# A change to a kernel

A Trainium2 kernel in raw Bass. Each change is traced through the code before it is run; then its result is given, and at the end why.

## The inputs

From the reference program:

~~~python
kernel_name = 'mk_early_fusion_d1_tok_img768_r4_9bf861'
~~~

The reference program's inputs, by name, type and shape:

~~~text
x: float32 [64, 3, 224, 224]
txt: float32 [64, 128, 192]
L0_tok_ln_w: float32 [768]
L0_tok_ln_b: float32 [768]
L0_tok_W: float32 [768, 192]
L0_tok_b: float32 [192]
L0_tok_pos_emd: float32 [1, 196, 192]
L0_attn_A_log: float32 [192, 16]
L0_attn_W_bc: float32 [32, 192]
L0_attn_b_bc: float32 [32]
L0_attn_W_1: float32 [1, 192]
L0_attn_b_1: float32 [1]
L0_attn_W_d: float32 [192, 1]
L0_attn_b_d: float32 [192]
L0_ffn_Wg: float32 [128, 192]
L0_ffn_e_bias: float32 [128]
L0_ffn_W_gate_up: float32 [128, 192, 928]
L0_ffn_W_down: float32 [128, 464, 192]
L0_ffn_Wsg: float32 [192, 928]
L0_ffn_Wsu: float32 [192, 928]
L0_ffn_Wsd: float32 [928, 192]
~~~

## The kernel

This version passes the check below. Parts that the changes do not touch are left out, as marked.

~~~python
from contextlib import ExitStack
import concourse.bass as bass
from concourse import mybir
F32 = mybir.dt.float32
BF16 = mybir.dt.bfloat16
U32 = mybir.dt.uint32
ALU = mybir.AluOpType
ACT = mybir.ActivationFunctionType
AX = mybir.AxisListType
B, L, D, N = 64, 324, 192, 16
IMG, TXT = 196, 128
PATCH, PC = 768, 6
ROWS = (98, 98, 128)
OFF = (0, 98, 196)
PAIRS = B // 2
T_ALL = B * L
LO, HI = 128, D - 128
E, CAP, TOPK = 128, 192, 6
HID, HC = 464, 116
NF = HID // HC
SHID = 928
NJ = SHID // HC
HALF = CAP // 2
SCALE = 2.5
EPS = 1e-5
BIG = 3.0e38
XW = D + 2
class Turn:
    def __init__(self, v, p, h):
        self.v, self.p, self.h = v, p, h
    @classmethod
    def fixed(cls, n):
        return cls(n, n % 2, n // 2)
    def plus(self, k):
        return Turn(self.v + k, (self.p + k) % 2, self.h + (self.p + k) // 2)
def wait(eng, sem, value):
    if not (isinstance(value, int) and value <= 0):
        eng.wait_ge(sem, value)
def schedule(engine):
    at = []
    def put(piece, lag, k, **steps):
        if engine in steps:
            at.append((steps[engine], len(at), (piece, lag, k)))
    for n in range(N):
        b, lag = 2 * (n - 2) + 1, 0
        if b < 0:
            b, lag = b + 32, -1
        put("fill_b", lag, n, pe=b, act=b + 1, pool=b + 2)
        d, lag = (2 * n - 1.5, 0) if n else (30.5, -1)
        put("decay", lag, n, act=d + 0.3)
        put("scan", 0, n, dve=2 * n)
        put("fill_c", 0, n, pe=2 * n, dve=2 * n + 1.2, pool=2 * n + 2)
    for k in range(3):
        put("down_a", 3, k, pe=0.1 + 2 * k)
        put("down", 3, k, pe=1.1 + 2 * k, dve=2.1 + 2 * k)
        put("store_out", 3, k, sp=2.6 + 2 * k)
        put("resid", 1, k, pe=4.9 + 1.8 * k, dve=5.7 + 1.8 * k)
        put("x2_turn", 1, k, pe=15.2 + 1.1 * k, act=16.2 + 1.1 * k)
        put("x1_turn", -1, k, pe=18.2 + 1.1 * k, act=19.2 + 1.1 * k)
        put("step_size", -1, k, pe=25.2 + k, act=26.2 + k)
    put("load_x", -2, 0, sp=1.5)
    put("load_txt", -1, 0, sp=14)
    put("ln2_stats", 1, 0, dve=10.3, act=11.3)
    put("ln2_apply", 1, 0, dve=12.3, act=13)
    put("emb_scale", -1, 0, dve=11.1)
    put("ln1_stats", -1, 0, dve=12.4, act=13.4)
    put("ln1_apply", -1, 0, dve=14.4, act=15.4)
    for k in range(2):
        put("gate", 1, k, pe=22.1 + k, act=23.3 + k)
        put("emb_a", -2, k, pe=8.5 + 6 * k, act=7.5 + 5.2 * k)
# ... lines 71 to 87 left out
SCHEDULE = {engine: schedule(engine) for engine in ("pe", "act", "dve", "pool", "sp")}
WORK, SUMS = 0, 1
BANK = {"resid": WORK, "x2_turn": WORK, "gate": WORK, "count": WORK, "x1_turn": WORK, "bc_values": WORK, "step_size": WORK, "find": WORK,
        "down": SUMS, "emb": SUMS}
FIRST_BODY, LOOP_FROM, LOOP_TO, LAST_BODY = -2, 3, 29, PAIRS + 2
def pieces(engine, i):
    return [x for x in SCHEDULE[engine] if (PAIRS - 1 if x[0] in ("find_a", "find") else 0) <= i - x[1] < PAIRS]
def bank_uses(i):
    return [sum(BANK.get(kind) == bank for kind, _, _ in pieces("pe", i)) for bank in (WORK, SUMS)]
def use_number(i, before):
    def use(piece, k, ago=0):
        bank = BANK[piece]
        same = [(x[0], x[2]) for x in pieces("pe", i - ago) if BANK.get(x[0]) == bank]
        return before[bank] - (len(same) if ago else 0) + same.index((piece, k)) + 1
    return use
def run_bodies(eng, engine, body):
    before = [0, 0]
# ... lines 105 to 107 left out
        before = add(bank_uses(i), 1)
# ... lines 109 to 114 left out
    before = add(steady, LOOP_TO - LOOP_FROM)
    for i in range(LOOP_TO, LAST_BODY + 1):
        body(Turn.fixed(i), pieces(engine, i), use_number(i, before))
        before = add(bank_uses(i), 1)
def build(nc, a, out):
    dram_x = nc.dram_tensor("token_rows", (T_ALL + CAP, XW), F32).ap()
    dram_cnt = nc.dram_tensor("running_counts", (E * B, L), F32).ap()
    with ExitStack() as outer:
        ident = outer.enter_context(nc.sbuf_tensor("ident", [128, 128], F32))
        found = tuple(outer.enter_context(nc.sbuf_tensor(name, [HALF, 2, E], F32)) for name in ("base", "row"))
        with ExitStack() as ctx:
            phase1(nc, ctx, a, out, dram_x, dram_cnt, ident, found)
        with ExitStack() as ctx:
            phase2(nc, ctx, a, out, dram_x, dram_cnt, ident, found)
class Buffers:
    def __init__(self, nc, ctx, ident, found):
        sb = lambda name, shape, dt=F32: ctx.enter_context(nc.sbuf_tensor(name, shape, dt))
# ... lines 132 to 151 left out
        self.ws_d = sb("ws_d", [HC, NJ, D])
        two = lambda name, shape, dt=F32, n=2: [sb(f"{name}{p}", shape, dt) for p in range(n)]
        self.x_in = sb("x_in", [128, 2, PC, IMG])
        self.x_sq = sb("x_sq", [128, PC, IMG])
        self.emb = sb("emb", [ROWS[0], 2, 2, 196])
        self.h = two("h", [128, 2, 3, D])
        self.h2 = two("h2_", [128, 2, 3, D])
        self.xn = sb("xn", [128, 2, 3, LO])
        self.xm = two("xm", [128, 3, 2, HI])
        self.x2 = sb("x2", [128, 2, 3, XW])
        self.moments = two("moments", [128, 6, 6])
        self.mean_var = two("mean_var", [128, 6, 2])
        self.xf = sb("xf", [128, 3, L])
        self.x2f = two("x2f", [128, 3, L])
        self.delta = two("delta", [128, 3, L])
        self.du = two("du", [128, 3, L])
        self.soft = sb("soft", [128, 3, L])
        self.bcv = sb("bcv", [32, 3, L])[:]
        self.mid_part = sb("mid_part", [32, 3, L], BF16)
        self.parts = two("parts", [96, 3, L], BF16)
        self.decay = two("decay", [128, 3, L])
        self.b_wide = two("b_wide", [128, 3, L])
        self.state = two("state", [128, 3, L], n=4)
        self.y = two("y", [128, 3, L])
        self.th = sb("th", [HC, 2, L])
        self.ag = sb("ag", [HC, 2, L])
        self.inter = sb("inter", [HC, NJ, 2, L])
        self.gt = sb("gt", [128, 6, E])
        self.ch = sb("ch", [128, 6, E])
        self.mask = sb("mask", [128, 6, E], BF16)
        self.top8 = sb("top8", [128, 6, 8])
        self.stat = sb("stat", [128, 3, 6, 6])
        self.cnt = sb("cnt", [E, 2 * L])
        self.run = sb("run", [E, 1])
        self.ps = ctx.enter_context(nc.psum_tensor("ps", [128, 8, 512], F32))
def prepare(nc, ctx, a, out, dram_x, b):
    sem = lambda name: ctx.enter_context(nc.semaphore(name))
    counted, filled, made, loaded, prepared = sem("counted"), sem("filled"), sem("made"), sem("loaded"), sem("prepared")
    mean_full, bias_full, a_exp, padded = sem("mean_full"), sem("bias_full"), sem("a_exp"), sem("padded")
    with ExitStack() as tmp:
        sb = lambda name, shape, dt=F32: tmp.enter_context(nc.sbuf_tensor(name, shape, dt))
# ... lines 193 to 199 left out
        zero_tiles = [b.ident[:], b.ident_bf[:], b.pick[:], b.wbc[:], b.wg[:, 1:3], b.ws_g[:, 1:3], b.ws_u[:, 1:3], b.zeros[:],
                      b.gt[:], b.x2[:, :, :, D:XW], b.run[:], b.stat[:], b.block_of[:], *(t[:, :, 0:2, :] for t in (*b.h, *b.h2)),
                      *(t[:, :, 0:1] for t in b.decay)]
        loads = [
            (w_raw, a["w_tok"]), (ln_w, a["ln_w"]), (ln_b, a["ln_b"]), (b_tok, a["b_tok"].broadcast_to([ROWS[0], D])),
# ... lines 205 to 227 left out
        with nc.Block() as block:
            @block.gpsimd
            def _(pool):
                nc.gpsimd.iota(slot_int, [[1, CAP]], base=0, channel_multiplier=0).then_inc(counted, 1)
                nc.gpsimd.iota(lane_int, [[0, 1]], base=0, channel_multiplier=B).then_inc(counted, 1)
                pool.wait_ge(filled, len(zero_tiles))
                for tile in (b.ident, b.ident_bf):
                    nc.gpsimd.affine_select(out=tile[:], in_=tile[:], compare_op=ALU.not_equal, fill=1.0, base=0,
                                            pattern=[[-1, 128]], channel_multiplier=1).then_inc(made, 1)
                for part in range(3):
                    pool.wait_ge(made, 2 + part)
                    rows = b.pick[32 * part:32 * part + 32, :]
                    nc.gpsimd.affine_select(out=rows, in_=rows, compare_op=ALU.not_equal, fill=1.0, base=0,
                                            pattern=[[-1, 32]], channel_multiplier=1).then_inc(made, 1)
                pool.wait_ge(made, 5)
            @block.sync
            def _(sp):
                sp.wait_ge(filled, len(zero_tiles))
                for to, source in loads[0::2]:
                    sp.dma_start(to, source).then_inc(loaded, 16)
                for k in range(2):
                    rows = slice(T_ALL + HALF * k, T_ALL + HALF * k + HALF)
                    sp.dma_start(dram_x[rows], b.zeros[0:HALF, 0:XW]).then_inc(padded, 16)
                    sp.dma_start(out[rows], b.zeros[0:HALF, 0:D]).then_inc(padded, 16)
                sp.wait_ge(padded, 64)
            @block.vector
            def _(dve):
                done = [0]
                def step(ins):
                    done[0] += 1
                    ins.then_inc(prepared, 1)
                    dve.wait_ge(prepared, done[0])
# ... lines 260 to 268 left out
                for c in range(PC):
                    step(nc.vector.tensor_scalar(b.w_tok[:, c, 0:D], w_raw[:, c, :], ln_w[:, c:c + 1], None, ALU.mult))
                for c in range(PC):
                    step(nc.vector.tensor_scalar(b.xf[:].rearrange("p a b -> p (a b)")[:, 128 * c:128 * c + 128],
                                                 b.ones[:], ln_b[:, c:c + 1], None, ALU.mult))
                dve.wait_ge(mean_full, 1)
                step(nc.vector.tensor_tensor(b.w_tok[:, :, 0:D], b.w_tok[:, :, 0:D],
# ... lines 276 to 284 left out
                dve.wait_ge(a_exp, 1)
                step(nc.vector.tensor_scalar(b.a_neg[:], b.a_neg[:], -1.0, None, ALU.mult))
                step(nc.vector.scalar_tensor_tensor(b.bd[:], b.wd[:], b1, b.bd[:], ALU.mult, ALU.add))
                step(nc.vector.tensor_scalar(b.ws_d[:], b.ws_d[:], 0.5, None, ALU.mult))
            @block.scalar
            def _(act):
                act.wait_ge(filled, len(zero_tiles))
                for to, source in loads[1::2]:
                    act.dma_start(to, source).then_inc(loaded, 16)
                act.wait_ge(loaded, 16 * len(loads))
                nc.scalar.activation(b.a_neg[:], b.a_neg[:], ACT.Exp).then_inc(a_exp, 1)
            @block.tensor
            def _(pe):
                pe.wait_ge(prepared, 3 + PC)
                for c in range(PC):
                    mm = nc.tensor.matmul(b.ps[:, 0, 0:D], mean_w, b.w_tok[:, c, 0:D], start=(c == 0), stop=(c == PC - 1))
                mm.then_inc(mean_full, 1)
                pe.wait_ge(prepared, 3 + 2 * PC)
                for c in range(PC):
                    wide = b.xf[:].rearrange("p a b -> p (a b)")[:, 128 * c:128 * c + ROWS[0]]
                    mm = nc.tensor.matmul(b.ps[0:ROWS[0], 1, 0:D], wide, w_raw[:, c, :], start=(c == 0), stop=(c == PC - 1))
                mm.then_inc(bias_full, 1)
def phase1(nc, ctx, a, out, dram_x, dram_cnt, ident, found):
    b = Buffers(nc, ctx, ident, found)
    prepare(nc, ctx, a, out, dram_x, b)
    sem = lambda name: ctx.enter_context(nc.semaphore(name))
    ps, stat = b.ps, b.stat
    flat = ps[:].rearrange("p b c -> p (b c)")
    b_bank, c_bank = 0, 2 * 512
    gu_ps = ps[0:HC, 4:6, 0:L]
    work, sums = ps[:, 6, :], ps[:, 7, :]
    x_loaded, sq_ready, sq_used = sem("x_loaded"), sem("sq_ready"), sem("sq_used")
    txt_loaded = [sem(f"txt_loaded{p}") for p in range(2)]
    work_full, work_free = sem("work_full"), sem("work_free")
    sums_full, sums_free = sem("sums_full"), sem("sums_free")
    emb_var, emb_log, emb_r0, emb_done = sem("emb_var"), sem("emb_log"), sem("emb_r0"), sem("emb_done")
    ln_var = [sem(f"ln{k}_var") for k in (1, 2)]
    ln_log = [sem(f"ln{k}_log") for k in (1, 2)]
    ln_r0 = [sem(f"ln{k}_r0") for k in (1, 2)]
    ln_scale = [sem(f"ln{k}_scale") for k in (1, 2)]
    ln_done = [sem(f"ln{k}_done") for k in (1, 2)]
    parts_ready = sem("parts_ready")
    soft_abs, soft_exp, soft_ready, du_ready = sem("soft_abs"), sem("soft_exp"), sem("soft_ready"), sem("du_ready")
    decay_ready, scan_done = sem("decay_ready"), sem("scan_done")
    b_full, b_copied, input_ready = sem("b_full"), sem("b_copied"), sem("input_ready")
    c_full, c_used, y_added = sem("c_full"), sem("c_used"), sem("y_added")
    resid_done = sem("resid_done")
    mask_ready, factor_ready, cnt_ready = sem("mask_ready"), sem("factor_ready"), sem("cnt_ready")
    block_step, find_ready = sem("block_step"), sem("find_ready")
    g_full, th_ready, g_used = sem("g_full"), sem("th_ready"), sem("g_used")
    u_full, inter_ready, out_ready = sem("u_full"), sem("inter_ready"), sem("out_ready")
    out_stored = [[sem(f"out_stored{p}{k}") for k in range(3)] for p in range(2)]
    rows_stored, cnt_stored = sem("rows_stored"), sem("cnt_stored")
    waited = sem("waited")
    LINKS = {"emb": 7, "ln1": 5, "ln2": 5, "bc": 4, "soft": 1, "choose": 5, "weigh": 4}
    chains = {k: sem(f"chain_{k}") for k in LINKS}
    class Chain:
        def __init__(self, eng, name, t, start=0):
            self.eng, self.sem, self.base, self.n = eng, chains[name], LINKS[name] * t.v, start
        def __call__(self, ins, alone=False):
            self.n += 1
            ins.then_inc(self.sem, 1)
            self.eng.wait_ge(self.sem, self.base + self.n)
            if alone:
                self.eng.sem_inc(waited, 1)
    def token_rows(dram, t, k):
        return dram[bass.ds(t.v * (2 * L), 2 * L)].rearrange("(b r) d -> r b d", b=2)[OFF[k]:OFF[k] + ROWS[k]]
    with nc.Block() as block:
        @block.sync
        def _(sp):
            def body(i, todo, use):
                for kind, lag, k in todo:
                    t = i.plus(-lag)
                    if kind == "load_x":
                        wait(sp, emb_var, t.v)
                        sp.dma_start(b.x_in[:], a["x"][bass.ds(t.v * 2, 2)].rearrange("b p c t -> p b c t")).then_inc(x_loaded, 16)
                    elif kind == "load_txt":
                        wait(sp, resid_done, t.v - 1)
                        sp.dma_start(b.h[t.p][:, :, 2, :], a["txt"][bass.ds(t.v * 2, 2)].rearrange("b r d -> r b d")).then_inc(txt_loaded[t.p], 16)
                    elif kind == "store_out":
                        sp.wait_ge(sums_free, use("down", k))
                        sp.dma_start(token_rows(out, t, k), b.h2[t.p][0:ROWS[k], :, k, :]).then_inc(out_stored[t.p][k], 16)
                    elif kind == "store_mid":
                        sp.wait_ge(factor_ready, t.v + 1)
                        for c in range(3):
                            sp.dma_start(token_rows(dram_x, t, c), b.x2[0:ROWS[c], :, c, :]).then_inc(rows_stored, 16)
                        sp.wait_ge(cnt_ready, t.v + 1)
                        sp.dma_start(dram_cnt.rearrange("(e b) l -> e b l", e=E)[:, bass.ds(t.v * 2, 2), :],
                                     b.cnt[:].rearrange("e (b l) -> e b l", b=2)).then_inc(cnt_stored, 16)
            run_bodies(sp, "sp", body)
            for p in range(2):
                for k in range(3):
                    sp.wait_ge(out_stored[p][k], 16 * PAIRS // 2)
            sp.wait_ge(rows_stored, 48 * PAIRS)
            sp.wait_ge(cnt_stored, 16 * PAIRS)
        @block.gpsimd
        def _(pool):
            def body(i, todo, use):
                for kind, lag, n in todo:
                    t = i.plus(-lag)
                    if kind == "fill_b":
                        if n == 0:
                            pool.wait_ge(du_ready, t.v + 1)
                        pool.wait_ge(b_copied, N * t.v + n + 1)
                        wait(pool, y_added, 15 * t.v + (max(n - 4, 1) if n >= 4 else n - 3))
                        nc.gpsimd.tensor_tensor(b.state[n % 4][:], b.du[t.p][:], b.b_wide[n % 2][:], ALU.mult).then_inc(input_ready, 1)
                    elif kind == "fill_c" and n > 0:
                        pool.wait_ge(c_used, N * t.v + n + 1)
                        y = b.y[t.p][:]
                        if n == 1:
                            wait(pool, resid_done, t.v - 1)
                            nc.gpsimd.tensor_tensor(y, b.state[0][:], b.state[1][:], ALU.add).then_inc(y_added, 1)
                        else:
                            pool.wait_ge(y_added, 15 * t.v + n - 1)
                            nc.gpsimd.tensor_tensor(y, y, b.state[n % 4][:], ALU.add).then_inc(y_added, 1)
            run_bodies(pool, "pool", body)
        @block.scalar
        def _(act):
            def rsqrt_guess(m, rows, cols, var_sem, log_sem, out_sem, t):
                act.wait_ge(var_sem, t.v + 1)
                nc.scalar.activation(stat[0:rows, m, 5, 0:cols], stat[0:rows, m, 4, 0:cols], ACT.Ln).then_inc(log_sem, 1)
                act.wait_ge(log_sem, t.v + 1)
                nc.scalar.activation(stat[0:rows, m, 5, 0:cols], stat[0:rows, m, 5, 0:cols], ACT.Exp, scale=-0.5).then_inc(out_sem, 1)
            def body(i, todo, use):
                for kind, lag, k in todo:
                    t = i.plus(-lag)
                    if kind == "decay":
                        if k == 0:
                            act.wait_ge(du_ready, t.v + 1)
                        wait(act, scan_done, N * t.v + k - 1)
                        to = b.decay[k % 2]
                        nc.scalar.activation(to[:, 0:2, 1:L], b.delta[t.p][:, 0:2, 1:L], ACT.Exp, scale=b.a_neg[:, 0, k:k + 1])
                        nc.scalar.activation(to[:, 2, 1:L], b.delta[t.p][:, 2, 1:L], ACT.Exp, scale=b.a_neg[:, 1, k:k + 1]).then_inc(decay_ready, 1)
                    elif kind == "fill_b":
                        act.wait_ge(b_full, N * t.v + k + 1)
                        wait(act, input_ready, N * t.v + k - 1)
                        nc.scalar.activation(b.b_wide[k % 2][:].rearrange("p a t -> p (a t)"), flat[:, b_bank:b_bank + 3 * L], ACT.Copy).then_inc(b_copied, 1)
                    elif kind == "emb_a":
                        act.wait_ge(x_loaded, 16 * t.v + 16)
                        wait(act, sq_used, 2 * t.v + k)
                        nc.scalar.activation(b.x_sq[:], b.x_in[:, k], ACT.Square).then_inc(sq_ready, 1)
                    elif kind == "emb":
                        act.wait_ge(sums_full, use(kind, k))
                        if k == 0:
                            wait(act, emb_done, t.v)
                        nc.scalar.activation(b.emb[:, k].rearrange("p a b -> p (a b)"), sums[0:ROWS[0], 0:392], ACT.Copy).then_inc(sums_free, 1)
                    elif kind == "emb_stats":
                        rsqrt_guess(0, ROWS[0], 4, emb_var, emb_log, emb_r0, t)
                    elif kind in ("ln1_stats", "ln2_stats"):
                        m = int(kind[2]) - 1
                        rsqrt_guess(m + 1, 128, 6, ln_var[m], ln_log[m], ln_r0[m], t)
                    elif kind in ("ln1_apply", "ln2_apply"):
                        m = int(kind[2]) - 1
                        act.wait_ge(ln_scale[m], t.v + 1)
                        if m == 0:
                            wait(act, du_ready, t.v)
                            source, to, width = b.h[t.p], b.xn, LO
                        else:
                            wait(act, cnt_ready, t.v)
                            wait(act, rows_stored, 48 * t.v)
# ... lines 445 to 452 left out
                    elif kind == "x1_turn":
                        act.wait_ge(work_full, use(kind, k))
                        if k == 0:
                            wait(act, du_ready, t.v)
                        nc.scalar.activation(b.xf[:, k, :], work[:, 0:L], ACT.Copy).then_inc(work_free, 1)
                    elif kind == "x2_turn":
                        act.wait_ge(work_full, use(kind, k))
                        if k == 0:
                            wait(act, u_full, 2 * NJ * (t.v - 1))
                        nc.scalar.activation(b.x2f[t.p][:, k, :], work[:, 0:L], ACT.Copy).then_inc(work_free, 1)
                    elif kind == "bc_values":
                        act.wait_ge(work_full, use(kind, k))
                        wait(act, parts_ready, t.v)
                        nc.scalar.activation(b.bcv[:, 0, :], work[0:32, 0:L], ACT.Identity, bias=b.bc_bias[:, 0:1])
                        nc.scalar.activation(b.bcv[:, 1, :], work[32:64, 0:L], ACT.Identity, bias=b.bc_bias[:, 1:2])
                        nc.scalar.activation(b.bcv[:, 2, :], work[64:96, 0:L], ACT.Copy).then_inc(work_free, 1)
                    elif kind == "step_size":
                        col = 1 if k == 2 else 0
                        act.wait_ge(work_full, use(kind, k))
                        if k == 0:
                            wait(act, du_ready, t.v)
                            wait(act, decay_ready, N * (t.v - 1))
                        scale, bias = b.wd[:, col:col + 1], b.bd[:, col:col + 1]
# ... lines 476 to 486 left out
                        nc.scalar.activation(b.gt[0:98, 3 * k:3 * k + 2, :], work[0:98, 0:256].rearrange("p (k e) -> p k e", k=2), ACT.Tanh, scale=0.5)
                        nc.scalar.activation(b.gt[:, 3 * k + 2, :], work[:, 256:384], ACT.Tanh, scale=0.5).then_inc(work_free, 1)
                    elif kind == "up_g":
                        act.wait_ge(g_full, 2 * NJ * t.v + k + 1)
                        wait(act, g_used, 2 * NJ * t.v + k - 1)
                        nc.scalar.activation(b.th[:, k % 2], gu_ps[:, k % 2], ACT.Tanh, scale=0.5).then_inc(th_ready, 1)
            run_bodies(act, "act", body)
        @block.vector
        def _(dve):
            def newton(m, rows, cols, link):
                s = stat[0:rows, m, :, 0:cols]
                link(nc.vector.tensor_tensor(s[:, 0, :], s[:, 5, :], s[:, 5, :], ALU.mult))
                link(nc.vector.scalar_tensor_tensor(s[:, 1, :], s[:, 0, :], -0.5, s[:, 4, :], ALU.mult, ALU.mult))
                link(nc.vector.scalar_tensor_tensor(s[:, 3, :], s[:, 1, :], 1.5, s[:, 5, :], ALU.add, ALU.mult))
                return s[:, 3, :]
            def body(i, todo, use):
                for kind, lag, k in todo:
                    t = i.plus(-lag)
                    if kind == "scan":
                        dve.wait_ge(decay_ready, N * t.v + k + 1)
                        dve.wait_ge(input_ready, N * t.v + k + 1)
                        s = b.state[k % 4][:].rearrange("p a t -> p (a t)")
                        nc.vector.tensor_tensor_scan(s, b.decay[k % 2][:].rearrange("p a t -> p (a t)"), s, 0.0,
                                                     ALU.mult, ALU.add).then_inc(scan_done, 1)
                    elif kind == "fill_c":
                        dve.wait_ge(c_full, N * t.v + k + 1)
                        dve.wait_ge(scan_done, N * t.v + k + 1)
                        s = b.state[k % 4][:].rearrange("p a t -> p (a t)")
                        nc.vector.tensor_tensor(s, s, flat[:, c_bank:c_bank + 3 * L], ALU.mult).then_inc(c_used, 1)
                    elif kind == "down":
                        dve.wait_ge(sums_full, use(kind, k))
                        r, to = ROWS[k], b.h2[t.p]
                        ins = nc.vector.tensor_tensor(to[0:r, :, k, :], to[0:r, :, k, :], sums[0:r, 0:2 * D].rearrange("p (b d) -> p b d", b=2), ALU.add)
                        ins.then_inc(sums_free, 1)
                        if k == 2:
                            dve.wait_ge(sums_free, use(kind, k))
                            nc.vector.memset(stat[0:1, 0, 2, 4:5], 0.0).then_inc(out_ready, 1)
                    elif kind == "resid":
                        dve.wait_ge(work_full, use(kind, k))
                        wait(dve, out_stored[t.p][k], 16 * t.h)
                        r = ROWS[k]
                        nc.vector.tensor_tensor(b.h2[t.p][0:r, :, k, 0:LO], b.h[t.p][0:r, :, k, 0:LO],
                                                work[0:r, 0:2 * LO].rearrange("p (b d) -> p b d", b=2), ALU.add)
                        nc.vector.tensor_tensor(b.h2[t.p][0:r, :, k, LO:D], b.h[t.p][0:r, :, k, LO:D],
                                                work[0:r, 2 * LO:2 * LO + 2 * HI].rearrange("p (b d) -> p b d", b=2), ALU.add).then_inc(work_free, 1)
                        if k == 2:
                            dve.wait_ge(work_free, use(kind, k))
                            nc.vector.memset(stat[0:1, 0, 2, 5:6], 0.0).then_inc(resid_done, 1)
                    elif kind == "emb_stats":
# ... lines 536 to 538 left out
                        s = stat[0:ROWS[0], 0, :, 0:4]
                        link(nc.vector.tensor_scalar(s[:, 0, :], col(D), 1.0 / PATCH, None, ALU.mult))
                        link(nc.vector.tensor_tensor(s[:, 1, :], s[:, 0, :], s[:, 0, :], ALU.mult))
                        link(nc.vector.scalar_tensor_tensor(s[:, 2, :], col(D + 2), 1.0 / PATCH, s[:, 1, :], ALU.mult, ALU.subtract))
                        nc.vector.tensor_scalar(s[:, 4, :], s[:, 2, :], 0.0, EPS, ALU.max, ALU.add).then_inc(emb_var, 1)
                    elif kind == "emb_scale":
                        dve.wait_ge(emb_r0, t.v + 1)
# ... lines 546 to 548 left out
                        to = b.h[t.p][0:ROWS[0], :, 0:2, :]
                        link(nc.vector.tensor_tensor(to, b.emb[:, :, :, 0:D], r, ALU.mult))
                        nc.vector.tensor_tensor(to, to, b.pos[:].unsqueeze(1).broadcast_to([ROWS[0], 2, 2, D]), ALU.add).then_inc(emb_done, 1)
                    elif kind in ("ln1_stats", "ln2_stats"):
                        m = int(kind[2]) - 1
                        if m == 0:
                            dve.wait_ge(emb_done, t.v + 1)
                            dve.wait_ge(txt_loaded[t.p], 16 * t.h + 16)
                            source = b.h[t.p]
                        else:
                            dve.wait_ge(resid_done, t.v + 1)
                            source = b.h2[t.p]
# ... lines 561 to 569 left out
                    elif kind in ("ln1_apply", "ln2_apply"):
# ... lines 571 to 573 left out
                        r = newton(m + 1, 128, 6, link)
                        nc.vector.scalar_tensor_tensor(stat[:, m + 1, 2, :], b.mean_var[m][:, :, 0], -1.0, r, ALU.mult, ALU.mult).then_inc(ln_scale[m], 1)
                    elif kind == "bc_values":
                        dve.wait_ge(work_free, use(kind, k))
                        wait(dve, c_full, N * (t.v - 1))
                        p, v = b.parts[t.p], b.bcv
                        link = Chain(dve, "bc", t)
# ... lines 581 to 586 left out
                    elif kind == "softplus":
                        dve.wait_ge(soft_ready, t.v + 1)
                        dve.wait_ge(work_free, use("step_size", 2))
                        wait(dve, input_ready, N * (t.v - 1))
                        link = Chain(dve, "soft", t)
                        link(nc.vector.tensor_tensor(b.delta[t.p][:], b.delta[t.p][:], b.soft[:], ALU.add))
                        nc.vector.tensor_tensor(b.du[t.p][:], b.delta[t.p][:], b.xf[:], ALU.mult).then_inc(du_ready, 1)
                    elif kind == "choose":
                        link = Chain(dve, "choose", t, (0, 2, 4)[k])
# ... lines 596 to 610 left out
                    elif kind == "weigh":
                        link = Chain(dve, "weigh", t, (0, 1)[k])
                        den = b.top8[:, :, 0]
                        if k == 0:
                            dve.wait_ge(mask_ready, t.v + 1)
                            link(nc.vector.tensor_tensor(b.ch[:], b.gt[:], b.mask[:], ALU.mult))
                        else:
                            link(nc.vector.tensor_reduce(den, b.ch[:], AX.X, ALU.add))
                            link(nc.vector.tensor_scalar(den, den, 1e-20, None, ALU.add))
                            link(nc.vector.reciprocal(b.top8[:, :, 1], den))
                            nc.vector.tensor_scalar(b.x2[:, :, :, D], b.top8[:, :, 1].rearrange("p (b k) -> p b k", b=2), SCALE / 4, None, ALU.mult).then_inc(factor_ready, 1)
                    elif kind == "count":
                        dve.wait_ge(work_full, use(kind, k))
# ... lines 624 to 638 left out
                    elif kind == "find":
                        dve.wait_ge(work_full, use(kind, k))
                        nc.vector.tensor_scalar(b.base[:], work[0:HALF, 0:2 * E].rearrange("p (q e) -> p q e", q=2), float(L), None, ALU.mult)
                        nc.vector.tensor_copy(b.row[:], work[0:HALF, 2 * E:4 * E].rearrange("p (q e) -> p q e", q=2)).then_inc(work_free, 1)
                    elif kind == "up_g":
                        dve.wait_ge(th_ready, 2 * NJ * t.v + k + 1)
                        wait(dve, inter_ready, 2 * NJ * t.v + k - 1)
                        nc.vector.scalar_tensor_tensor(b.ag[:, k % 2], b.th[:, k % 2], 1.0, gu_ps[:, k % 2], ALU.add, ALU.mult).then_inc(g_used, 1)
                    elif kind == "up_u":
                        dve.wait_ge(u_full, 2 * NJ * t.v + k + 1)
                        dve.wait_ge(g_used, 2 * NJ * t.v + k + 1)
                        if k == 0:
                            wait(dve, out_ready, t.v)
                        nc.vector.tensor_tensor(b.inter[:, k // 2, k % 2], b.ag[:, k % 2], gu_ps[:, k % 2], ALU.mult).then_inc(inter_ready, 1)
            run_bodies(dve, "dve", body)
        @block.tensor
        def _(pe):
            def up(weights, t, k):
                q, to, cols = k % 2, gu_ps[:, k % 2, :], slice(HC * (k // 2), HC * (k // 2) + HC)
                nc.tensor.matmul(to, weights[:, 0, cols], b.x2f[t.p][:, q, :], start=True, stop=False)
                return nc.tensor.matmul(to, weights[:, 1 + q, cols], b.x2f[t.p][:, 2, :], start=False, stop=True)
            def spread(t, n, c, bank):
                rhs, edge = b.parts[t.p][:, c, :], 512 - L
                row = lambda q: b.pick[:, 16 * q + n:16 * q + n + 1].broadcast_to([96, 128])
                to = lambda first, last: flat[:, bank + first:bank + last]
                nc.tensor.matmul(to(0, L), row(0), rhs, start=True, stop=True)
                nc.tensor.matmul(to(L, 512), row(1), rhs[:, 0:edge], start=True, stop=True)
                nc.tensor.matmul(to(512, 2 * L), row(1), rhs[:, edge:L], start=True, stop=True)
                return nc.tensor.matmul(to(2 * L, 3 * L), b.pick2[:, n, :], rhs, start=True, stop=True)
            def body(i, todo, use):
                for kind, lag, k in todo:
                    t = i.plus(-lag)
                    if BANK.get(kind) == WORK:
                        wait(pe, work_free, use(kind, k) - 1)
                    elif kind in ("down_a", "emb_a"):
                        wait(pe, sums_free, use(kind[:-2], k) - 1)
                    if kind == "fill_b":
                        if k == 0:
                            pe.wait_ge(parts_ready, t.v + 1)
                        wait(pe, b_copied, N * t.v + k)
                        spread(t, k, 0, b_bank).then_inc(b_full, 1)
                    elif kind == "fill_c":
                        wait(pe, c_used, N * t.v + k)
                        spread(t, k, 1, c_bank).then_inc(c_full, 1)
                    elif kind in ("down_a", "down"):
                        pe.wait_ge(inter_ready, 2 * NJ * (t.v + 1))
                        q = 0 if kind == "down_a" else 1
                        for j in range(NJ):
                            mm = nc.tensor.matmul(sums[0:ROWS[k], D * q:D * q + D], b.inter[:, j, q, OFF[k]:OFF[k] + ROWS[k]], b.ws_d[:, j, :],
                                                  start=(j == 0), stop=(j == NJ - 1))
                        if q == 1:
                            mm.then_inc(sums_full, 1)
                    elif kind == "resid":
                        pe.wait_ge(y_added, 15 * (t.v + 1))
                        for q in range(3):
                            mm = nc.tensor.transpose(work[0:ROWS[k], 128 * q:128 * q + 128], b.y[t.p][:, q, OFF[k]:OFF[k] + ROWS[k]], b.ident[:])
                        mm.then_inc(work_full, 1)
                    elif kind in ("x1_turn", "x2_turn"):
                        m = int(kind[1]) - 1
                        pe.wait_ge(ln_done[m], t.v + 1)
                        x = (b.xn, b.x2)[m]
                        for c in range(3):
                            r = ROWS[c]
                            source = x[0:r, k, c, 0:LO] if k < 2 else b.xm[m][0:r, c].rearrange("p b d -> p (b d)")
                            mm = nc.tensor.transpose(work[:, OFF[c]:OFF[c] + r], source, b.ident[0:r, 0:r])
                        mm.then_inc(work_full, 1)
# ... lines 705 to 724 left out
                    elif kind in ("emb_a", "emb"):
                        pe.wait_ge(sq_ready, 2 * t.v + k + 1)
                        c = 0 if kind == "emb_a" else 1
                        at = slice(98 * c, 98 * c + 98)
                        for f in range(PC):
# ... lines 730 to 753 left out
EXPERT_ORDER = [
# ... lines 755 to 757 left out
E_FIRST, E_FROM, E_TO, E_LAST = -3, 3, 125, E
def run_experts(eng, body):
    def todo(i):
        return [x for x in EXPERT_ORDER if 0 <= i - x[1] < E]
    for i in range(E_FIRST, E_FROM):
        body(Turn.fixed(i), todo(i))
    with eng.Fori(0, (E_TO - E_FROM) // 2) as r:
        for q in range(2):
            start = Turn.fixed(E_FROM + q)
            body(Turn(start.v + 2 * r, start.p, start.h + r), EXPERT_ORDER)
    for i in range(E_TO, E_LAST + 1):
        body(Turn.fixed(i), todo(i))
def phase2(nc, ctx, a, out, dram_x, dram_cnt, ident, found):
    sb = lambda name, shape, dt=F32: ctx.enter_context(nc.sbuf_tensor(name, shape, dt))
    sem = lambda name: ctx.enter_context(nc.semaphore(name))
    KC = D // 2
# ... lines 774 to 776 left out
    two = lambda name, shape, dt=F32: [sb(f"{name}{p}", shape, dt) for p in range(2)]
# ... lines 778 to 791 left out
    ps = ctx.enter_context(nc.psum_tensor("e_ps", [128, 8, 512], F32))
    g_ps, u_ps = ps[0:HC, 0:2, 0:2 * CAP], ps[0:HC, 2:4, 0:2 * CAP]
    slots_counted = sem("slots_counted")
    with nc.Block() as block:
        @block.gpsimd
        def _(pool):
            nc.gpsimd.iota(slot_int[:], [[HALF, 2]], base=0, channel_multiplier=1).then_inc(slots_counted, 1)
        @block.vector
        def _(dve):
            dve.wait_ge(slots_counted, 1)
            nc.vector.tensor_copy(tk[:, 0, :], slot_int[:])
# ... lines 803 to 812 left out
    with nc.Block() as block:
        @block.sync
        def _(sp):
            def body(i, todo):
                for kind, lag in todo:
                    t = i.plus(-lag)
                    if kind == "load_up":
                        wait(sp, e_u_full, t.v - 1)
                        sp.dma_start(w_up[t.p][:], a["we_up"][bass.ds(t.v, 1)].rearrange("o p c f -> p (o c) f")).then_inc(up_loaded[t.p], 16)
                    elif kind == "load_down":
                        wait(sp, down_full, t.v - 1)
                        sp.dma_start(w_down[t.p][:], a["we_down"][bass.ds(t.v, 1)].rearrange("o p c f -> p (o c) f")).then_inc(down_loaded[t.p], 16)
            run_experts(sp, body)
        @block.gpsimd
        def _(pool):
            def body(i, todo):
                for kind, lag in todo:
                    t = i.plus(-lag)
                    if kind == "row":
                        pool.wait_ge(row_ready, t.v + 1)
                        wait(pool, passed_ready, t.v - 1)
                        pool.sem_inc(waited, 1)
                        for q in range(2):
                            nc.gpsimd.indirect_dma_start(counts[t.p][:, q, :], None, dram_cnt, bass.IndirectOffsetOnAxis(ap=row_idx[t.p][:, q:q + 1], axis=0)).then_inc(counts_loaded[t.p], 16)
                    elif kind == "token":
                        pool.wait_ge(token_ready, t.v + 1)
                        wait(pool, weight_ready, t.v - 1)
                        pool.sem_inc(waited, 1)
                        for q in range(2):
                            nc.gpsimd.indirect_dma_start(xg[t.p][:, q, :], None, dram_x, bass.IndirectOffsetOnAxis(ap=gather_idx[t.p][:, q:q + 1], axis=0)).then_inc(x_gathered[t.p], 16)
                    elif kind == "scatter":
                        pool.wait_ge(scatter_ready, t.v + 1)
                        pool.wait_ge(yo_ready, t.v + 1)
                        before = t.plus(-1)
                        wait(pool, added[before.p], 32 * before.h + 32)
                        pool.sem_inc(waited, 1)
                        for q in range(2):
                            nc.gpsimd.indirect_dma_start(out, bass.IndirectOffsetOnAxis(ap=scatter_idx[t.p][:, q:q + 1], axis=0), yo[t.p][:, q, :], None, compute_op=ALU.add).then_inc(added[t.p], 16)
            run_experts(pool, body)
            for p in range(2):
                pool.wait_ge(added[p], 32 * E // 2)
        @block.scalar
        def _(act):
            def body(i, todo):
                for kind, lag in todo:
                    t = i.plus(-lag)
                    if kind == "turn":
                        act.wait_ge(turn_full, t.v + 1)
                        wait(act, e_u_full, t.v - 1)
                        nc.scalar.activation(xgt[t.p][:].rearrange("p c s -> p (c s)"), ps[0:KC, 5, 0:2 * CAP], ACT.Copy).then_inc(xgt_ready, 1)
                    elif kind == "gate":
                        act.wait_ge(gate_full, t.v + 1)
                        wait(act, weight_ready, t.v)
                        nc.scalar.activation(tw[:], ps[0:HALF, 6, 0:2], ACT.Tanh, scale=0.5).then_inc(tw_ready, 1)
                    elif kind == "up_g":
                        act.wait_ge(e_g_full, t.v + 1)
                        wait(act, e_g_used, t.v)
                        nc.scalar.activation(th[:], g_ps, ACT.Tanh, scale=0.5).then_inc(e_th_ready, 1)
            run_experts(act, body)
        @block.vector
        def _(dve):
            def body(i, todo):
                for kind, lag in todo:
                    t = i.plus(-lag)
                    if kind == "row":
                        wait(dve, counts_loaded[t.p], 32 * t.h)
                        nc.vector.tensor_copy(row_idx[t.p][:], row[:, :, bass.ds(t.v, 1)].rearrange("p q o -> p (q o)")).then_inc(row_ready, 1)
                    elif kind == "token":
                        dve.wait_ge(counts_loaded[t.p], 32 * t.h + 32)
                        slots = tk[:, 0, :].unsqueeze(2).broadcast_to([HALF, 2, L])
                        nc.vector.tensor_tensor(passed[:], counts[t.p][:], slots, ALU.is_le).then_inc(passed_ready, 1)
                        dve.wait_ge(passed_ready, t.v + 1)
                        nc.vector.tensor_reduce(tk[:, 1, :], passed[:], AX.X, ALU.add).then_inc(sum_ready, 1)
                        dve.wait_ge(sum_ready, t.v + 1)
                        nc.vector.tensor_tensor(tk[:, 1, :], tk[:, 1, :], base[:, :, bass.ds(t.v, 1)].rearrange("p q o -> p (q o)"), ALU.add).then_inc(token_steps, 1)
                        dve.wait_ge(token_steps, 2 * t.v + 1)
                        nc.vector.scalar_tensor_tensor(tk[:, 2, :], tk[:, 1, :], float(T_ALL), tk[:, 0, :], ALU.is_ge, ALU.mult).then_inc(token_steps, 1)
                        dve.wait_ge(token_steps, 2 * t.v + 2)
                        wait(dve, x_gathered[t.p], 32 * t.h)
                        nc.vector.tensor_tensor(tokens[:, :, bass.ds(t.v, 1)].rearrange("p q o -> p (q o)"), tk[:, 1, :], tk[:, 2, :], ALU.add)
                        nc.vector.tensor_tensor(gather_idx[t.p][:], tk[:, 1, :], tk[:, 2, :], ALU.add).then_inc(token_ready, 1)
                    elif kind == "up_g":
                        dve.wait_ge(e_th_ready, t.v + 1)
                        wait(dve, e_inter_ready, t.v)
                        nc.vector.scalar_tensor_tensor(ag[:], th[:], 1.0, g_ps, ALU.add, ALU.mult).then_inc(e_g_used, 1)
                    elif kind == "down":
                        dve.wait_ge(down_full, t.v + 1)
                        dve.wait_ge(weight_ready, t.v + 1)
                        wait(dve, added[t.p], 32 * t.h)
                        nc.vector.tensor_tensor(yo[t.p][:], ps[0:HALF, 4, 0:2 * D].rearrange("p (q d) -> p q d", q=2),
                                                weight[t.p][:].unsqueeze(2).broadcast_to([HALF, 2, D]), ALU.mult).then_inc(yo_ready, 1)
                        nc.vector.tensor_copy(scatter_idx[t.p][:], tokens[:, :, bass.ds(t.v, 1)].rearrange("p q o -> p (q o)")).then_inc(scatter_ready, 1)
                    elif kind == "up_u":
                        dve.wait_ge(e_u_full, t.v + 1)
                        dve.wait_ge(e_g_used, t.v + 1)
                        wait(dve, down_full, t.v)
                        nc.vector.tensor_tensor(inter[:], ag[:], u_ps, ALU.mult).then_inc(e_inter_ready, 1)
                    elif kind == "gate":
                        dve.wait_ge(tw_ready, t.v + 1)
                        dve.wait_ge(x_gathered[t.p], 32 * t.h + 32)
                        wait(dve, yo_ready, t.v - 1)
                        nc.vector.scalar_tensor_tensor(weight[t.p][:], tw[:], 1.0, xg[t.p][:, :, D], ALU.add, ALU.mult).then_inc(weight_ready, 1)
            run_experts(dve, body)
        @block.tensor
        def _(pe):
            def apply(to_bank, t, first):
                for f in range(NF):
                    for c in range(2):
                        mm = nc.tensor.matmul(ps[0:HC, to_bank + f // 2, CAP * (f % 2):CAP * (f % 2) + CAP],
                                              w_up[t.p][:, c, first + HC * f:first + HC * f + HC], xgt[t.p][:, c, :], start=(c == 0), stop=(c == 1))
                return mm
            def body(i, todo):
                for kind, lag in todo:
                    t = i.plus(-lag)
                    if kind == "turn":
                        pe.wait_ge(x_gathered[t.p], 32 * t.h + 32)
                        wait(pe, xgt_ready, t.v)
                        for c in range(2):
                            for q in range(2):
                                mm = nc.tensor.transpose(ps[0:KC, 5, CAP * c + HALF * q:CAP * c + HALF * q + HALF], xg[t.p][:, q, KC * c:KC * c + KC], ident[0:HALF, 0:HALF])
                        mm.then_inc(turn_full, 1)
                    elif kind == "gate":
                        pe.wait_ge(xgt_ready, t.v + 1)
                        pe.wait_ge(up_loaded[t.p], 16 * t.h + 16)
                        wait(pe, tw_ready, t.v)
                        for q in range(2):
                            for c in range(2):
                                mm = nc.tensor.matmul(ps[0:HALF, 6, q:q + 1], xgt[t.p][:, c, HALF * q:HALF * q + HALF], w_up[t.p][:, c, 2 * HID:2 * HID + 1], start=(c == 0), stop=(c == 1))
                        mm.then_inc(gate_full, 1)
                    elif kind == "up_g":
                        wait(pe, e_g_used, t.v)
                        apply(0, t, 0).then_inc(e_g_full, 1)
                    elif kind == "up_u":
                        wait(pe, e_inter_ready, t.v)
                        apply(2, t, HID).then_inc(e_u_full, 1)
                    elif kind == "down":
                        pe.wait_ge(e_inter_ready, t.v + 1)
                        pe.wait_ge(down_loaded[t.p], 16 * t.h + 16)
                        wait(pe, yo_ready, t.v)
                        for q in range(2):
                            for f in range(NF):
                                at = CAP * (f % 2) + HALF * q
                                mm = nc.tensor.matmul(ps[0:HALF, 4, D * q:D * q + D], inter[:, f // 2, at:at + HALF], w_down[t.p][:, f, :], start=(f == 0), stop=(f == NF - 1))
                        mm.then_inc(down_full, 1)
# ... lines 957 to 985 left out
def kernel(**inputs):
# ... lines 987 to 991 left out
    for name, value in _layout(inputs).items():
        arrays[f"in_{name}"] = np.ascontiguousarray(value)
        args[name] = nc.dram_tensor(f"in_{name}", value.shape, mybir.dt.from_np(value.dtype), kind="ExternalInput").ap()
    out = nc.dram_tensor("out_rows", (T_ALL + CAP, D), F32, kind="ExternalOutput").ap()
# ... lines 996 to 999 left out
~~~

## The check

Each version is built for the chip and then run in the instruction-level simulator with its race detector on. The run must end, and the outputs must be finite and agree with the reference within bounds. A version can fail by a data race, a semaphore race, a deadlock, NaN or inf, wrong values, a read of memory that it has not written, or a refusal by the build. The simulator fills memory that was never written with NaN and refuses most reads of bytes that still belong to an earlier tile.

## Change 1, to the kernel above

~~~diff
--- before.py
+++ after.py
@@ -42,14 +42,13 @@
         if engine in steps:
             at.append((steps[engine], len(at), (piece, lag, k)))
     for n in range(N):
-        b, lag = 2 * (n - 2) + 1, 0
-        if b < 0:
-            b, lag = b + 32, -1
-        put("fill_b", lag, n, pe=b, act=b + 1, pool=b + 2)
+        b, lag = (2 * n - 1.1, 0) if n else (30.9, -1)
+        put("fill_b", lag, n, pe=b, dve=b + 0.9)
         d, lag = (2 * n - 1.5, 0) if n else (30.5, -1)
         put("decay", lag, n, act=d + 0.3)
         put("scan", 0, n, dve=2 * n)
-        put("fill_c", 0, n, pe=2 * n, dve=2 * n + 1.2, pool=2 * n + 2)
+        put("fill_c", 0, n, pe=2 * n - 0.4, act=2 * n + 0.5, pool=2 * n + 1.8)
+        put("add_y", 0, n, pool=2 * n + 2.7)
     for k in range(3):
         put("down_a", 3, k, pe=0.1 + 2 * k)
         put("down", 3, k, pe=1.1 + 2 * k, dve=2.1 + 2 * k)
@@ -170,7 +169,7 @@
         self.mid_part = sb("mid_part", [32, 3, L], BF16)
         self.parts = two("parts", [96, 3, L], BF16)
         self.decay = two("decay", [128, 3, L])
-        self.b_wide = two("b_wide", [128, 3, L])
+        self.c_wide = two("c_wide", [128, 3, L])
         self.state = two("state", [128, 3, L], n=4)
         self.y = two("y", [128, 3, L])
         self.th = sb("th", [HC, 2, L])
@@ -326,8 +325,8 @@
     parts_ready = sem("parts_ready")
     soft_abs, soft_exp, soft_ready, du_ready = sem("soft_abs"), sem("soft_exp"), sem("soft_ready"), sem("du_ready")
     decay_ready, scan_done = sem("decay_ready"), sem("scan_done")
-    b_full, b_copied, input_ready = sem("b_full"), sem("b_copied"), sem("input_ready")
-    c_full, c_used, y_added = sem("c_full"), sem("c_used"), sem("y_added")
+    b_full, input_ready = sem("b_full"), sem("input_ready")
+    c_full, c_copied, c_used, y_added = sem("c_full"), sem("c_copied"), sem("c_used"), sem("y_added")
     resid_done = sem("resid_done")
     mask_ready, factor_ready, cnt_ready = sem("mask_ready"), sem("factor_ready"), sem("cnt_ready")
     block_step, find_ready = sem("block_step"), sem("find_ready")
@@ -382,13 +381,11 @@
             def body(i, todo, use):
                 for kind, lag, n in todo:
                     t = i.plus(-lag)
-                    if kind == "fill_b":
-                        if n == 0:
-                            pool.wait_ge(du_ready, t.v + 1)
-                        pool.wait_ge(b_copied, N * t.v + n + 1)
-                        wait(pool, y_added, 15 * t.v + (max(n - 4, 1) if n >= 4 else n - 3))
-                        nc.gpsimd.tensor_tensor(b.state[n % 4][:], b.du[t.p][:], b.b_wide[n % 2][:], ALU.mult).then_inc(input_ready, 1)
-                    elif kind == "fill_c" and n > 0:
+                    if kind == "fill_c":
+                        pool.wait_ge(c_copied, N * t.v + n + 1)
+                        pool.wait_ge(scan_done, N * t.v + n + 1)
+                        nc.gpsimd.tensor_tensor(b.state[n % 4][:], b.state[n % 4][:], b.c_wide[n % 2][:], ALU.mult).then_inc(c_used, 1)
+                    elif kind == "add_y" and n > 0:
                         pool.wait_ge(c_used, N * t.v + n + 1)
                         y = b.y[t.p][:]
                         if n == 1:
@@ -415,10 +412,10 @@
                         to = b.decay[k % 2]
                         nc.scalar.activation(to[:, 0:2, 1:L], b.delta[t.p][:, 0:2, 1:L], ACT.Exp, scale=b.a_neg[:, 0, k:k + 1])
                         nc.scalar.activation(to[:, 2, 1:L], b.delta[t.p][:, 2, 1:L], ACT.Exp, scale=b.a_neg[:, 1, k:k + 1]).then_inc(decay_ready, 1)
-                    elif kind == "fill_b":
-                        act.wait_ge(b_full, N * t.v + k + 1)
-                        wait(act, input_ready, N * t.v + k - 1)
-                        nc.scalar.activation(b.b_wide[k % 2][:].rearrange("p a t -> p (a t)"), flat[:, b_bank:b_bank + 3 * L], ACT.Copy).then_inc(b_copied, 1)
+                    elif kind == "fill_c":
+                        act.wait_ge(c_full, N * t.v + k + 1)
+                        wait(act, c_used, N * t.v + k - 1)
+                        nc.scalar.activation(b.c_wide[k % 2][:].rearrange("p a t -> p (a t)"), flat[:, c_bank:c_bank + 3 * L], ACT.Copy).then_inc(c_copied, 1)
                     elif kind == "emb_a":
                         act.wait_ge(x_loaded, 16 * t.v + 16)
                         wait(act, sq_used, 2 * t.v + k)
@@ -502,17 +499,19 @@
             def body(i, todo, use):
                 for kind, lag, k in todo:
                     t = i.plus(-lag)
-                    if kind == "scan":
+                    if kind == "fill_b":
+                        if k == 0:
+                            dve.wait_ge(du_ready, t.v + 1)
+                        dve.wait_ge(b_full, N * t.v + k + 1)
+                        into = flat[:, b_bank:b_bank + 3 * L]
+                        nc.vector.tensor_tensor(into, into, b.du[t.p][:].rearrange("p a t -> p (a t)"), ALU.mult).then_inc(input_ready, 1)
+                    elif kind == "scan":
                         dve.wait_ge(decay_ready, N * t.v + k + 1)
                         dve.wait_ge(input_ready, N * t.v + k + 1)
+                        wait(dve, y_added, 15 * t.v + (max(k - 4, 1) if k >= 4 else k - 3))
                         s = b.state[k % 4][:].rearrange("p a t -> p (a t)")
-                        nc.vector.tensor_tensor_scan(s, b.decay[k % 2][:].rearrange("p a t -> p (a t)"), s, 0.0,
+                        nc.vector.tensor_tensor_scan(s, b.decay[k % 2][:].rearrange("p a t -> p (a t)"), flat[:, b_bank:b_bank + 3 * L], 0.0,
                                                      ALU.mult, ALU.add).then_inc(scan_done, 1)
-                    elif kind == "fill_c":
-                        dve.wait_ge(c_full, N * t.v + k + 1)
-                        dve.wait_ge(scan_done, N * t.v + k + 1)
-                        s = b.state[k % 4][:].rearrange("p a t -> p (a t)")
-                        nc.vector.tensor_tensor(s, s, flat[:, c_bank:c_bank + 3 * L], ALU.mult).then_inc(c_used, 1)
                     elif kind == "down":
                         dve.wait_ge(sums_full, use(kind, k))
                         r, to = ROWS[k], b.h2[t.p]
@@ -675,10 +674,10 @@
                     if kind == "fill_b":
                         if k == 0:
                             pe.wait_ge(parts_ready, t.v + 1)
-                        wait(pe, b_copied, N * t.v + k)
+                        wait(pe, scan_done, N * t.v + k)
                         spread(t, k, 0, b_bank).then_inc(b_full, 1)
                     elif kind == "fill_c":
-                        wait(pe, c_used, N * t.v + k)
+                        wait(pe, c_copied, N * t.v + k)
                         spread(t, k, 1, c_bank).then_inc(c_full, 1)
                     elif kind in ("down_a", "down"):
                         pe.wait_ge(inter_ready, 2 * NJ * (t.v + 1))
~~~

### Trace

1. The diff, hunk by hunk.
 - Schedule: `fill_b` gets pe=2n-1.1 and dve=2n-0.2 (n=0: 30.9 and 31.8, lag -1). `fill_c` gets pe=2n-0.4, act=2n+0.5, pool=2n+1.8. New `add_y` is at pool=2n+2.7.
 - Buffers: `b_wide` becomes `c_wide`, same size and count.
 - Semaphores: `b_copied` goes, `c_copied` comes.
 - Pool: the B multiply goes. `fill_c` multiplies `state[n%4]` by `c_wide[n%2]`, and `add_y` adds into `y`.
 - ScalarE: copies banks 2-3 to `c_wide`.
 - VectorE: `fill_b` multiplies banks 0-1 in place by `du`. `scan` reads that PSUM region and writes `state`. The C multiply goes.
 - TensorE: `fill_b` waits on `scan_done`, `fill_c` on `c_copied`.

2. Removed waits. Pool lost `du_ready`, `b_copied` and the `y_added` slot wait. ScalarE lost `b_full` and `input_ready`. VectorE lost `c_full` and its own `scan_done`. TensorE lost `b_copied` and `c_used`. Each needs a successor at the place where its bytes are now touched.

3. Banks 0-1. `3 * L` = 972 columns, so columns 0 to 971 lie in banks 0 and 1. Could TensorE overwrite them while VectorE still uses them? PE `fill_b` k waits `scan_done, N*t.v + k`. For t=0,k=0 the value is 0 and the wait is skipped. For t=0,k=1 it is 1, so scan 0 has completed. For t=5,k=7 it is 87, which is scan 6 of turn 5. For t=5,k=0 it is 80, scan 15 of turn 4. Scan k itself waits `input_ready, N*t.v + k + 1`, so the in-place product is covered transitively. In the other direction, `dve.wait_ge(b_full, N * t.v + k + 1)` precedes the product. Prepare's use of banks 0 and 1 ended in an earlier Block.

4. Same-engine read after write on VectorE: the product writes PSUM and the scan reads it next. The Trainium skill warns that the drain does not make this safe without a semaphore. Here the product increments `input_ready`, and scan waits for exactly that count: t=0,k=0 gives 1, t=0,k=15 gives 16. All increments come from this one queue in order, so the count cannot be met by another.

5. Operand rules. The product has one PSUM input (`into`) and one SBUF input (`du`). The scan has `decay` in SBUF and one PSUM input. The skill allows at most one PSUM tensor input and requires 4-byte writes into PSUM; both are F32. All start at partition 0, so no quadrant mismatch arises. The write spans two banks; the skill's one-bank limit is for a matmul output, and whether the builder takes a VectorE write across two banks is not checked here. Pool's operands, `state`, `c_wide` and `y`, are all SBUF.

6. Written bits. `spread` issues every matmul with `start=True`, each to its own columns, so each overwrites. VectorE writes do not change the bits, and the next `spread` does not accumulate on the product. Values therefore hold.

7. Scan semantics. Before, data1 was `s`, holding du·B. Now data1 is the PSUM du·B and the output is `state`. Column 0 of each decay segment is zeroed in prepare through `t[:, :, 0:1]`, and the exp writes only `1:L`. The same recurrence results.

8. State slot reuse. Does scan k overwrite `state[k%4]` before Pool has finished k-4? The wait is `15 * t.v + (max(k - 4, 1) if k >= 4 else k - 3)`. Add n raises the count to 15t+n. At k=4 the wait is 15t+1, when add 1 has read slots 0 and 1. At k=9 it is 15t+5, add 5, slot 1. At k=0,t=1 it is 12, add 12 of turn 0, slot 0. At k=3,t=1 it is 15, add 15, slot 3. Each add waited `c_used` n+1, so Pool's multiply is finished as well. Add 1's wait for 16t+2 covers multiplies 0 and 1.

9. `c_wide`. ScalarE writes slot k%2 after `c_used, N*t.v + k - 1`: k=2 waits 16t+1, the multiply of 0; k=0,t=1 waits 15, multiply 14, same slot 0; k=1,t=1 waits 16, multiply 15. Pool reads after `c_copied` 16t+n+1 and `scan_done` 16t+n+1. Every element is written by a 972-wide copy first.

10. Banks 2-3. PE `fill_c` k waits `c_copied` 16t+k, so copy k-1 has read the banks. ScalarE waits `c_full` 16t+k+1. No VectorE access to these banks remains. Concurrent ScalarE reads of 2-3 and VectorE use of 0-1 hit separate banks.

11. Pool against itself. In-place `state` then `add_y` of the same n: guarded by `pool.wait_ge(c_used, ...)`. `y` chain: n=2 waits 15t+1, n=15 waits 15t+14. Reuse of `y[t.p]` at n=1 waits `resid_done, t.v - 1`, meaning turn t-2's transposes have been consumed. The resid transposes wait 15(t+1), unchanged.

12. `du`, `delta` and `parts` reuse. Softplus of t waits `input_ready, N*(t.v-1)`: all products of turn t-2 are finished, and these are now the readers of `du[t.p]`. `delta` is read by decay, guarded by `decay_ready, N*(t.v-1)` in step_size. `parts` is read by both fills; the `c_full, N*(t.v-1)` wait stands after fill_c 15 at pe 29.6, later than fill_b 15 at 28.9, and the skill states that matmuls complete in program order. `decay[k%2]` is guarded by `scan_done` 16t+k-1, unchanged.

13. Deadlock. One slot: PE B at 2n-1.1, VectorE product at 2n-0.2, scan at 2n, next PE B at 2n+0.9. Decay n at 2n-1.2 needs scan n-2 at 2n-4. PE C at 2n-0.4 needs copy n-1 at 2n-1.5. Copy n at 2n+0.5 needs multiply n-2 at 2n-2.2. Multiply n at 2n+1.8 needs scan n at 2n. Scan k needs add k-4 at 2k-5.3, for k below 4 the preceding body's add. Every edge points from an earlier position to a later one.

14. Turn edge. Turn t's product 0 sits at dve 31.8 of body t-1 and waits `du_ready, t+1` on the queue that also runs softplus. If softplus came later in that queue it would hang. The softplus position is in the left-out lines 71-87; decay 0 at act 30.8 already waits on the same count, which suggests an earlier place, and nothing printed puts it after 31.8. PE B 0 moved from 29 to 30.9, so `parts_ready` has more room. PE B 0 needs scan 15 at dve 30, earlier.

15. Names and space. `add_y` is absent from `BANK`, so bank numbering is unchanged; n=0 is skipped. `b_wide` has no printed use left; lines 193-199 and others are not visible. Size is unchanged.

16. Weighing. No fault was found in the printed lines. The riskiest new access is VectorE's in-place product in banks 0-1 against TensorE's next fill, closed by `wait(pe, scan_done, N * t.v + k)`. Residual risk lies in the hidden place of softplus and in builder rules about the two-bank write. The forecast is a pass.

Verdict before the run: it passes the check (chance of passing: 85 in 100).

### Result

The version passed the check. It also gave the right result on a Trainium2 chip.

## Why change 1 passed

A near version failed with a data race:

~~~text
RaceCondition: Single-core race (core 0)
READ(du0) without proper synchronization with prior op WRITE(du0) which is DVE instruction #84, but this READ is only synchronized with DVE instructions through #83.
Prior Instruction I-3599 : DVE TensorTensor wait:S[chain_soft]>=1 out=[dt.float32@du0_set:[[972, 128], [1, 972]]] in=[dt.float32@delta0_set:[[972, 128], [1, 972]], dt.float32@xf_set:[[972, 128], [1, 972]]] op=AluOpType.mult  update:S[du_ready]++1
Current Instruction I-3601 : DVE TensorTensor wait:S[b_full]>=1 out=[dt.float32@ps_set:[[4096, 128], [1, 972]]] in=[dt.float32@ps_set:[[4096, 128], [1, 972]], dt.float32@du0_set:[[972, 128], [1, 972]]] op=AluOpType.mult  update:S[input_ready]++1
~~~

From that version to this one:

~~~diff
--- before.py
+++ after.py
@@ -501,4 +501,6 @@
                     t = i.plus(-lag)
                     if kind == "fill_b":
+                        if k == 0:
+                            dve.wait_ge(du_ready, t.v + 1)
                         dve.wait_ge(b_full, N * t.v + k + 1)
                         into = flat[:, b_bank:b_bank + 3 * L]
~~~

The product `nc.vector.tensor_tensor(into, into, b.du[t.p]...)` moved from Pool to VectorE, where softplus writes `b.du[t.p]` on the same queue. That read could most easily have broken. Queue order alone does not make the write visible: the Trainium skill's VectorE page says the DRAIN does not make a same-engine read-after-write safe. The line that keeps it right is `if k == 0: dve.wait_ge(du_ready, t.v + 1)`, which waits on the increment that the softplus product itself carries. Later k follow on the same queue.

The near version lacks exactly those two lines, and its message names the pair. I-3599, the softplus multiply, writes du0 and increments `du_ready`. I-3601, the in-place PSUM product, reads du0 with only `wait:S[b_full]>=1`. That read is ordered with DVE instructions through #83, while the write is #84. `b_full` comes from TensorE, whose fill waits on `parts_ready` and `scan_done`, not on `du`.

Before the change, the Pool branch had `pool.wait_ge(du_ready, t.v + 1)` for a reader on another engine. The wait is still needed after the reader joins the writer's engine.

Other handoffs hold too, among them those through `input_ready` before the scan, `scan_done` before the next fill, and `y_added` before a state slot is rewritten.

The trace in hindsight. Steps 3, 4 and 8 close the main handoffs of banks 0-1 and the state slots. One detail is false: step 13 says that scan k needs add k-4, but scan 4 needs add 1, as step 8 has it. Add 1 stands at pool 4.7 and scan 4 at dve 8, so the edge still points forward and the conclusion of step 13 holds. The gap is the softplus write to the first product: step 4 applies the same-engine rule only to product and scan, step 12 treats only reuse of `du`, and step 14 sees the `du_ready` wait only as a possible hang, never as what orders the read. Step 1 does not list that wait as added on VectorE. Step 14 only infers softplus's place, which stands in left-out lines; the passing run settles that no hang follows. It also settles, in the simulator and on the chip, step 5's doubt about a VectorE write across two PSUM banks. Step 15's unseen uses of `b_wide` are settled by the build.

To carry over. When a reader moves onto the VectorE queue that also writes its operand, check that it still waits on the writer's completion semaphore, because program order on that queue does not make the write visible to the read.
